# Folding the last tile's residual input into its base PSUM accumulation ahead of the matmuls

A Trainium2 kernel in raw Bass, reviewed for correctness before it was run.

## The reference

~~~python
import numpy as np
import jax
import jax.numpy as jnp
def _softmax(x, axis=-1):
    return jax.nn.softmax(x, axis=axis)
def _gelu(x):
    return jax.nn.gelu(x, approximate=True)
def _silu(x):
    return jax.nn.silu(x)
def _sigmoid(x):
    return jax.nn.sigmoid(x)
def _layernorm(x, axis=-1, eps=1e-05):
    m = jnp.mean(x, axis=axis, keepdims=True)
    v = jnp.var(x, axis=axis, keepdims=True)
    return (x - m) / jnp.sqrt(v + eps)
def _scatter_add(tgt, idx, src, axis=0):
    return tgt.at[idx].add(src)
def _segment_sum(src, seg, n):
    return jax.ops.segment_sum(src, seg, n)
kernel_name = 'mk_cond_resid_d1_seqx_r8_9592f3'
def setup_inputs(seed: int=0):
    np.random.seed(seed)
    _w = jnp.asarray
    def _rec_inputs():
        import jax
        import jax.numpy as jnp
        _rk = jax.random.key(seed)
        x = -0.000125 + 0.9999 * jax.random.normal(jax.random.fold_in(_rk, 1), (64, 32, 512), jnp.float32)
        _lenS = 32 - jax.random.randint(jax.random.fold_in(_rk, 7), (64,), 0, max(1, 32 // 4) + 1, jnp.int32)
        _lenS2 = 32 - jax.random.randint(jax.random.fold_in(_rk, 8), (64,), 0, max(1, 32 // 4) + 1, jnp.int32)
        itok_B_0_7 = jax.random.randint(jax.random.fold_in(_rk, 11), (64,), 0, 8, jnp.int32)
        return (x, itok_B_0_7)
    x, itok_B_0_7 = _rec_inputs()
    def _L0_cond_setup():
        import jax, jax.numpy as jnp
        import numpy as np
        TOP_K = 2
        LANG_BIAS = 5.0
        SCALING = 32.0 / 16.0
        LANGUAGE_PAD_ID = -1
        key = jax.random.key(seed)
        ks = jax.random.split(key, 6)
        B, T, D, O, E, R = (4, 256, 512, 512, 8, 16)
        x = jax.random.normal(ks[0], (B, T, D), dtype=jnp.float32)
        language_ids = jax.random.randint(ks[1], (B,), 0, E).astype(jnp.int64)
        W = jax.random.normal(ks[2], (O, D), dtype=jnp.float32) * (1.0 / np.sqrt(D))
        Wr = jax.random.normal(ks[3], (E, D), dtype=jnp.float32) * (1.0 / np.sqrt(D))
        A = jax.random.normal(ks[4], (E, R, D), dtype=jnp.float32) * (1.0 / np.sqrt(D))
        Bm = jax.random.normal(ks[5], (O, R), dtype=jnp.float32) * 0.0
        Bm = jnp.broadcast_to(Bm, (E, O, R)) + jax.random.normal(ks[5], (E, O, R), dtype=jnp.float32) * 0.02
        return {'x': x, 'language_ids': language_ids, 'W': W, 'Wr': Wr, 'A': A, 'B': Bm}
    _L0_cond_all = _L0_cond_setup()
    _L0_cond_in = {k: v for k, v in _L0_cond_all.items() if k in ('W', 'Wr', 'A', 'B')}
    del _L0_cond_all
    return {'x': x, 'itok_B_0_7': itok_B_0_7, 'L0_cond_W': _L0_cond_in['W'], 'L0_cond_Wr': _L0_cond_in['Wr'], 'L0_cond_A': _L0_cond_in['A'], 'L0_cond_B': _L0_cond_in['B']}
def reference(x, itok_B_0_7, L0_cond_W, L0_cond_Wr, L0_cond_A, L0_cond_B):
    import jax
    import jax.numpy as jnp
    def _L0_cond_ref(x, language_ids, W, Wr, A, B):
        import jax, jax.numpy as jnp
        import numpy as np
        TOP_K = 2
        LANG_BIAS = 5.0
        SCALING = 32.0 / 16.0
        LANGUAGE_PAD_ID = -1
        base = jnp.einsum('btd,od->bto', x, W)
        E = Wr.shape[0]
        logits = jnp.einsum('btd,ed->bte', x.astype(jnp.float32), Wr.astype(jnp.float32))
        expert_targets = language_ids
        valid = expert_targets >= 0
        tgt = jnp.where(valid, expert_targets, 0)
        bias = jax.nn.one_hot(tgt, E, dtype=logits.dtype) * LANG_BIAS
        bias = jnp.where(valid[:, None], bias, 0.0)
        logits = logits + bias[:, None, :]
        topw, topi = jax.lax.top_k(logits, TOP_K)
        weights = jax.nn.softmax(topw, axis=-1)
        gates = jnp.sum(jax.nn.one_hot(topi, E, dtype=weights.dtype) * weights[..., None], axis=-2)
        gates = gates.astype(x.dtype)
        h = jnp.einsum('btd,erd->bter', x, A)
        lora_out = jnp.einsum('bter,bte,eor->bto', h, gates, B)
        return base + SCALING * lora_out
    x = x + _L0_cond_ref(x, itok_B_0_7, L0_cond_W, L0_cond_Wr, L0_cond_A, L0_cond_B)
    return x
_drawn_inputs = setup_inputs
def setup_inputs(seed=0):
    import zlib
    import numpy as np
    out = dict(_drawn_inputs(seed))
    spreads = {}
    factors = {'L0_cond_Wr': 5.002}
    for name, (base, spread) in spreads.items():
        noise = np.random.default_rng([zlib.crc32(name.encode()), seed]).standard_normal(out[name].shape)
        drawn = base * np.exp(spread * noise) if base else spread * noise
        out[name] = jnp.asarray(drawn.astype(out[name].dtype))
    for name, factor in factors.items():
        out[name] = (out[name] * factor).astype(out[name].dtype)
    return out
~~~

## The kernel before

This version passed the check below.

~~~python
import concourse.bass as bass
from concourse import mybir
from contextlib import ExitStack
FP32 = mybir.dt.float32
FP32R = mybir.dt.float32r
BF16 = mybir.dt.bfloat16
I32 = mybir.dt.int32
U32 = mybir.dt.uint32
ALU = mybir.AluOpType
ACT = mybir.ActivationFunctionType
P = 128
SEQS, SEQ_LEN, D = 64, 32, 512
O = 512
E, R = 8, 16
TOKENS = SEQS * SEQ_LEN
TILES = TOKENS // P
KC = D // P
BANK = 512
ER = E * R
BASE = O // 2
REST = O - BASE
HEADS = REST + ER + E
SLOTS = 3
LANG_BIAS = 5.0
SCALING = 2.0
WARM_UP = 9
WIDTH = HEADS + BASE
FIRST = (0, 1)
FIRST_X = len(FIRST) * P
IDS = 4
GROUPS = 4
GROUPED = GROUPS * SLOTS
def cond_resid_program(nc: bass.Bass, first: bass.AP, xT: bass.AP, x: bass.AP,
                       b: bass.AP, out: bass.AP):
    ctx = ExitStack()
    with ctx:
        def sb(name, shape, dt=FP32):
            return ctx.enter_context(nc.sbuf_tensor(name, shape, dt))
        def ps(name):
            return ctx.enter_context(nc.psum_tensor(name, [P, BANK], FP32))
        def sem(name):
            return ctx.enter_context(nc.semaphore(name))
        first_sb = sb("first_sb", [P, KC, FIRST_X + IDS + WIDTH])
        xT_sb = sb("xT_sb", [P, TILES - len(FIRST), KC * P])
        x_sb = sb("x_sb", [P, TILES, D])
        out_sb = sb("out_sb", [P, TILES, O])
        w_hi = sb("w_hi", [P, KC, WIDTH], FP32R)
        w_lo = sb("w_lo", [P, KC, WIDTH], FP32R)
        b_sb = sb("b_sb", [ER, O])
        b_hi = sb("b_hi", [ER, O], FP32R)
        b_lo = sb("b_lo", [ER, O], FP32R)
        expert = sb("expert", [P, E], I32)
        bias = sb("bias", [P, E])
        ident = sb("ident", [P, P])
        x_hi = sb("x_hi", [P, SLOTS, KC * P], FP32R)
        x_lo = sb("x_lo", [P, SLOTS, KC * P], FP32R)
        gh = [sb(f"gh{s}", [P, ER]) for s in range(SLOTS)]
        ghT_hi = [sb(f"ghT_hi{s}", [ER, P], FP32R) for s in range(SLOTS)]
        ghT_lo = [sb(f"ghT_lo{s}", [ER, P], FP32R) for s in range(SLOTS)]
        logits = sb("logits", [P, E])
        top = sb("top", [P, E])
        top_at = sb("top_at", [P, E], U32)
        top_atf = sb("top_atf", [P, 2])
        e2 = sb("e2", [P, 1])
        den = sb("den", [P, 1])
        rden = sb("rden", [P, 1])
        second = sb("second", [P, E])
        gate = sb("gate", [P, E])
        base_ps = [ps(f"base_ps{s}") for s in range(SLOTS)]
        heads_ps = [ps(f"heads_ps{s}") for s in range(SLOTS)]
        ghT_ps = ps("ghT_ps")
        warm_ps = ps("warm_ps")
        x_landed = sem("x_landed")
        xT_third = sem("xT_third")
        xT_group = sem("xT_group")
        x_group = sem("x_group")
        xT_last = sem("xT_last")
        x_last = sem("x_last")
        wh_landed = sem("wh_landed")
        wb_landed = sem("wb_landed")
        chunk_landed = [sem(f"chunk_landed{k}") for k in range(1, KC)]
        b_landed = sem("b_landed")
        out_stored = sem("out_stored")
        ident_zeroed = sem("ident_zeroed")
        ident_made = sem("ident_made")
        expert_made = sem("expert_made")
        bias_made = sem("bias_made")
        wh_hi_made = sem("wh_hi_made")
        w_hi_made = sem("w_hi_made")
        w_lo_made = sem("w_lo_made")
        b_hi_made = sem("b_hi_made")
        b_lo_made = sem("b_lo_made")
        chunk_hi_made = sem("chunk_hi_made")
        chunk_lo_made = sem("chunk_lo_made")
        x_hi_made = sem("x_hi_made")
        x_lo_made = sem("x_lo_made")
        heads_done = sem("heads_done")
        base_done = sem("base_done")
        logits_made = sem("logits_made")
        top_made = sem("top_made")
        top_at_made = sem("top_at_made")
        top_atf_made = sem("top_atf_made")
        e2_made = sem("e2_made")
        den_made = sem("den_made")
        rden_made = sem("rden_made")
        second_made = sem("second_made")
        gate_made = sem("gate_made")
        gh_made = sem("gh_made")
        transposed = sem("transposed")
        ghT_hi_made = sem("ghT_hi_made")
        ghT_lo_made = sem("ghT_lo_made")
        lora_heads_done = sem("lora_heads_done")
        lora_base_done = sem("lora_base_done")
        heads_read = sem("heads_read")
        out_made = sem("out_made")
        heads_cols, base_cols, all_cols = slice(0, HEADS), slice(HEADS, WIDTH), slice(0, WIDTH)
        chunks = [slice(k * P, (k + 1) * P) for k in range(KC)]
        first_x = [first_sb[:, k, 0:FIRST_X].rearrange("p (t c) -> p t c", c=P) for k in range(KC)]
        ids_at = FIRST_X
        ids_sb = first_sb[:, 0, ids_at:ids_at + 1].bitcast(I32)
        w_sb = first_sb[:, :, FIRST_X + IDS:]
        w = first[:, :, FIRST_X + IDS:]
        block = ctx.enter_context(nc.Block())
        @block.sync
        def _(sp):
            def load(dst, src, t, n, landed):
                sp.dma_start(dst[:, bass.ds(t, n), :], src[:, bass.ds(t, n), :]).then_inc(landed, 16)
            def store(t, n):
                sp.dma_start(out[:, bass.ds(t, n), :], out_sb[:, bass.ds(t, n), :]).then_inc(out_stored, 16)
            def load_xT(t, n, landed):
                load(xT_sb, xT, t - len(FIRST), n, landed)
            sp.dma_start(first_sb[:, 0, 0:FIRST_X + IDS], first[:, 0, 0:FIRST_X + IDS]).then_inc(x_landed, 16)
            sp.dma_start(w_sb[:, 0, base_cols], w[:, 0, base_cols]).then_inc(wb_landed, 16)
            for k in range(2, KC):
                sp.dma_start(first_sb[:, k, :], first[:, k, :]).then_inc(chunk_landed[k - 1], 16)
            load_xT(2, 1, xT_third)
            sp.dma_start(b_sb[:, :], b).then_inc(b_landed, 16)
            load_xT(3, SLOTS, xT_group)
            load(x_sb, x, 0, SLOTS, x_group)
            with sp.Fori(0, GROUPS - 2) as g:
                sp.wait_ge(xT_group, 16 * g + 16)
                sp.wait_ge(x_group, 16 * g + 16)
                load_xT(SLOTS * g + 3 + SLOTS, SLOTS, xT_group)
                load(x_sb, x, SLOTS * g + SLOTS, SLOTS, x_group)
            sp.wait_ge(x_group, 16 * (GROUPS - 1))
            load(x_sb, x, GROUPED - SLOTS, SLOTS, x_group)
            load_xT(GROUPED, TILES - GROUPED, xT_last)
            load(x_sb, x, GROUPED, TILES - GROUPED, x_last)
            with sp.Fori(0, GROUPS) as g:
                sp.wait_ge(out_made, SLOTS * g + SLOTS)
                store(SLOTS * g, SLOTS)
            for t in range(GROUPED, TILES - 2):
                sp.wait_ge(out_made, t + 1)
                store(t, 1)
            for t in range(TILES - 2, TILES):
                sp.wait_ge(heads_read, t + 1)
                sp.dma_start(out[:, t, BASE:O], out_sb[:, t, BASE:O]).then_inc(out_stored, 16)
                sp.wait_ge(out_made, t + 1)
                sp.dma_start(out[:, t, 0:BASE], out_sb[:, t, 0:BASE]).then_inc(out_stored, 16)
            sp.wait_ge(out_stored, 16 * (GROUPS + TILES - 2 - GROUPED + 4))
        @block.gpsimd
        def _(pool):
            nc.gpsimd.memset(ident[:, :], 0.0).then_inc(ident_zeroed, 1)
            nc.gpsimd.iota(expert[:, :], pattern=[[1, E]], base=0, channel_multiplier=0).then_inc(expert_made, 1)
            pool.wait_ge(ident_zeroed, 1)
            nc.gpsimd.affine_select(out=ident[:, :], in_=ident[:, :], compare_op=ALU.not_equal, fill=1.0, base=0,
                                    pattern=[[-1, P]], channel_multiplier=1).then_inc(ident_made, 1)
            def x_lower(t, s):
                pool.wait_ge(x_hi_made, t - 1)
                nc.gpsimd.tensor_tensor(x_lo[:, s, :], xT_sb[:, t - len(FIRST), :], x_hi[:, s, :].bitcast(FP32),
                                        ALU.subtract).then_inc(x_lo_made, 1)
            def chunk_lower(k, tiles):
                nc.gpsimd.tensor_tensor(x_lo[:, tiles, chunks[k]], first_x[k][:, tiles, :],
                                        x_hi[:, tiles, chunks[k]].bitcast(FP32), ALU.subtract).then_inc(chunk_lo_made, 1)
            for k in range(KC):
                pool.wait_ge(chunk_hi_made, k + 1)
                if k == 1:
                    chunk_lower(k, slice(0, 1))
                    chunk_lower(k, slice(1, 2))
                else:
                    chunk_lower(k, slice(0, 2))
            pool.wait_ge(b_lo_made, 1)
            x_lower(2, 2)
            with pool.Fori(0, GROUPS) as g:
                for j in range(3, 3 + SLOTS):
                    x_lower(SLOTS * g + j, j % SLOTS)
            for t in range(3 + GROUPED, TILES):
                x_lower(t, t % SLOTS)
        @block.scalar
        def _(act):
            def chunk_upper(k):
                nc.scalar.activation(x_hi[:, 0:2, chunks[k]], first_x[k], ACT.Copy).then_inc(chunk_hi_made, 1)
            def w_upper(k, cols):
                nc.scalar.activation(w_hi[:, k, cols], w_sb[:, k, cols], ACT.Copy).then_inc(w_hi_made, 1)
            def x_upper(t, s, landed, count):
                act.wait_ge(landed, count)
                if not (isinstance(t, int) and t < SLOTS):
                    act.wait_ge(base_done, t - SLOTS + 1)
                nc.scalar.activation(x_hi[:, s, :], xT_sb[:, t - len(FIRST), :], ACT.Copy).then_inc(x_hi_made, 1)
            def ghT_upper(t, s, src=ghT_ps):
                act.wait_ge(transposed, t + 1)
                nc.scalar.activation(ghT_hi[s][:, :], src[:, 0:P], ACT.Copy).then_inc(ghT_hi_made, 1)
            def exponential(t):
                act.wait_ge(top_made, t + 1)
                nc.scalar.activation(e2[:, :], top[:, 0:1], ACT.Exp, scale=-1.0,
                                     bias=top[:, 1:2]).then_inc(e2_made, 1)
            act.dma_start(w_sb[:, 0, heads_cols], w[:, 0, heads_cols]).then_inc(wh_landed, 16)
            act.dma_start(first_sb[:, 1, :], first[:, 1, :]).then_inc(chunk_landed[0], 16)
            act.wait_ge(x_landed, 16)
            chunk_upper(0)
            act.wait_ge(wb_landed, 16)
            w_upper(0, base_cols)
            for k in range(1, KC):
                act.wait_ge(chunk_landed[k - 1], 16)
                chunk_upper(k)
                w_upper(k, base_cols if k == 1 else all_cols)
            x_upper(2, 2, xT_third, 16)
            act.wait_ge(b_landed, 16)
            nc.scalar.activation(b_hi[:, :], b_sb[:, :], ACT.Copy).then_inc(b_hi_made, 1)
            exponential(0)
            def step(t, j, landed, count):
                x_upper(t + 1, (j + 1) % SLOTS, landed, count)
                ghT_upper(t - 1, (j - 1) % SLOTS)
                exponential(t)
            exponential(1)
            ghT_upper(0, 0)
            with act.Fori(0, GROUPS - 1) as g:
                for j in range(2, 2 + SLOTS):
                    step(SLOTS * g + j, j, xT_group, 16 * g + 16)
            for t in range(GROUPED - 1, TILES - 1):
                step(t, t, xT_last, 16)
            exponential(TILES - 1)
            ghT_upper(TILES - 2, (TILES - 2) % SLOTS)
            ghT_upper(TILES - 1, (TILES - 1) % SLOTS, warm_ps)
        @block.vector
        def _(dve):
            def ghT_lower(t, s, src=ghT_ps):
                dve.wait_ge(ghT_hi_made, t + 1)
                nc.vector.tensor_tensor(ghT_lo[s][:, :], src[:, 0:P], ghT_hi[s][:, :].bitcast(FP32),
                                        ALU.subtract).then_inc(ghT_lo_made, 1)
            def best_two(t, s):
                dve.wait_ge(heads_done, t + 1)
                nc.vector.tensor_tensor(logits[:, :], heads_ps[s][:, HEADS - E:HEADS], bias[:, :],
                                        ALU.add).then_inc(logits_made, 1)
                dve.wait_ge(bias_made, 1)
                dve.wait_ge(logits_made, t + 1)
                nc.vector.max(top[:, :], logits[:, :]).then_inc(top_made, 1)
                dve.wait_ge(bias_made, 1)
                dve.wait_ge(top_made, t + 1)
                nc.vector.max_index(top_at[:, :], top[:, :], logits[:, :]).then_inc(top_at_made, 1)
                dve.wait_ge(top_at_made, t + 1)
                nc.vector.tensor_copy(top_atf[:, :], top_at[:, 0:2]).then_inc(top_atf_made, 1)
                dve.wait_ge(e2_made, t + 1)
                nc.vector.tensor_scalar(den[:, :], e2[:, :], 1.0, 1.0 / SCALING, ALU.add, ALU.mult).then_inc(den_made, 1)
            def gates(t):
                dve.wait_ge(top_atf_made, t + 1)
                nc.vector.tensor_scalar(second[:, :], expert[:, :], top_atf[:, 1:2], e2[:, :],
                                        ALU.is_equal, ALU.mult).then_inc(second_made, 1)
                dve.wait_ge(den_made, t + 1)
                nc.vector.reciprocal(rden[:, :], den[:, :]).then_inc(rden_made, 1)
                dve.wait_ge(second_made, t + 1)
                nc.vector.scalar_tensor_tensor(gate[:, :], expert[:, :], top_atf[:, 0:1], second[:, :],
                                               ALU.is_equal, ALU.add).then_inc(gate_made, 1)
            def gated(t, s):
                dve.wait_ge(rden_made, t + 1)
                dve.wait_ge(gate_made, t + 1)
                nc.vector.scalar_tensor_tensor(
                    gh[s][:, :].rearrange("p (e r) -> p e r", r=R),
                    heads_ps[s][:, REST:REST + ER].rearrange("p (e r) -> p e r", r=R), rden[:, :],
                    gate[:, :].rearrange("p (e a) -> p e a", a=1).to_broadcast([P, E, R]),
                    ALU.mult, ALU.mult).then_inc(gh_made, 1)
            def out_rest(t, s, landed, count):
                dve.wait_ge(lora_heads_done, t + 1)
                dve.wait_ge(landed, count)
                nc.vector.tensor_tensor(out_sb[:, t, BASE:O], heads_ps[s][:, 0:REST], x_sb[:, t, BASE:O],
                                        ALU.add).then_inc(heads_read, 1)
            def out_base(t, s):
                dve.wait_ge(lora_base_done, t + 1)
                nc.vector.tensor_tensor(out_sb[:, t, 0:BASE], base_ps[s][:, 0:BASE], x_sb[:, t, 0:BASE],
                                        ALU.add).then_inc(out_made, 1)
            def step(t, j, landed, count):
                s, before = j % SLOTS, (j - 1) % SLOTS
                ghT_lower(t - 1, before)
                best_two(t, s)
                gates(t)
                gated(t, s)
                out_rest(t - 1, before, landed, count)
                out_base(t - 1, before)
            def w_lower(k, cols):
                nc.vector.tensor_tensor(w_lo[:, k, cols], w_sb[:, k, cols], w_hi[:, k, cols].bitcast(FP32),
                                        ALU.subtract).then_inc(w_lo_made, 1)
            def heads_upper(k):
                nc.vector.tensor_copy(w_hi[:, k, heads_cols], w_sb[:, k, heads_cols]).then_inc(wh_hi_made, 1)
            dve.wait_ge(wh_landed, 16)
            heads_upper(0)
            dve.wait_ge(wh_hi_made, 1)
            w_lower(0, heads_cols)
            dve.wait_ge(w_hi_made, 1)
            w_lower(0, base_cols)
            dve.wait_ge(expert_made, 1)
            dve.wait_ge(x_landed, 16)
            nc.vector.tensor_scalar(bias[:, :], expert[:, :], ids_sb, LANG_BIAS, ALU.is_equal,
                                    ALU.mult).then_inc(bias_made, 1)
            dve.wait_ge(chunk_landed[0], 16)
            heads_upper(1)
            dve.wait_ge(wh_hi_made, 2)
            w_lower(1, heads_cols)
            dve.wait_ge(w_hi_made, 2)
            w_lower(1, base_cols)
            for k in range(2, KC):
                dve.wait_ge(w_hi_made, k + 1)
                w_lower(k, heads_cols)
                w_lower(k, base_cols)
            dve.wait_ge(b_hi_made, 1)
            nc.vector.tensor_tensor(b_lo[:, :], b_sb[:, :], b_hi[:, :].bitcast(FP32),
                                    ALU.subtract).then_inc(b_lo_made, 1)
            best_two(0, 0)
            gates(0)
            gated(0, 0)
            best_two(1, 1)
            ghT_lower(0, 0)
            gates(1)
            gated(1, 1)
            out_rest(0, 0, x_group, 16)
            out_base(0, 0)
            step(2, 2, x_group, 16)
            step(3, 3, x_group, 16)
            with dve.Fori(1, GROUPS) as g:
                for j in range(1, 1 + SLOTS):
                    step(SLOTS * g + j, j, x_group, 16 * g + 16)
            for t in range(GROUPED + 1, TILES - 2):
                step(t, t, x_last, 16)
            t0, t1, t2 = range(TILES - 3, TILES)
            s0, s1, s2 = t0 % SLOTS, t1 % SLOTS, t2 % SLOTS
            ghT_lower(t0, s0)
            best_two(t1, s1)
            gates(t1)
            gated(t1, s1)
            out_rest(t0, s0, x_last, 16)
            out_base(t0, s0)
            best_two(t2, s2)
            ghT_lower(t1, s1)
            gates(t2)
            gated(t2, s2)
            out_rest(t1, s1, x_last, 16)
            out_base(t1, s1)
            ghT_lower(t2, s2, warm_ps)
            out_rest(t2, s2, x_last, 16)
            out_base(t2, s2)
        @block.tensor
        def _(pe):
            def product(dst, s, cols, k, n, last_n=2):
                xs = x_lo if n == 2 else x_hi
                ws = w_lo if n == 1 else w_hi
                return nc.tensor.matmul(dst, xs[:, s, chunks[k]], ws[:, k, cols],
                                        start=(k == 0 and n == 0), stop=(k == KC - 1 and n == last_n))
            def heads_product(s, k, n, last_n=2):
                return product(heads_ps[s][:, 0:HEADS], s, heads_cols, k, n, last_n)
            def base_product(s, k, n):
                return product(base_ps[s][:, 0:BASE], s, base_cols, k, n)
            def heads(s, ks):
                for k in ks:
                    for n in range(3):
                        last = heads_product(s, k, n)
                return last
            def base(s, ks):
                for k in ks:
                    for n in range(3):
                        last = base_product(s, k, n)
                return last
            def transpose(t, s, dst=ghT_ps):
                pe.wait_ge(gh_made, t + 1)
                nc.tensor.transpose(dst[:, 0:P], gh[s][:, :], ident[:, :]).then_inc(transposed, 1)
            def lora(t, s, heads_done_only=False):
                halves = ((heads_ps[s][:, 0:REST], slice(BASE, O), lora_heads_done),
                          (base_ps[s][:, 0:BASE], slice(0, BASE), lora_base_done))
                pe.wait_ge(ghT_hi_made, t + 1)
                for bs in (b_hi, b_lo):
                    for dst, cols, _ in halves:
                        nc.tensor.matmul(dst, ghT_hi[s][:, :], bs[:, cols], start=False, stop=False,
                                         skip_group_check=True)
                pe.wait_ge(ghT_lo_made, t + 1)
                for dst, cols, done in halves:
                    last = nc.tensor.matmul(dst, ghT_lo[s][:, :], b_hi[:, cols], start=False, stop=True,
                                            skip_group_check=True)
                    if done is lora_heads_done or not heads_done_only:
                        last.then_inc(done, 1)
            def tile_ready(t):
                pe.wait_ge(x_hi_made, t - 1)
                pe.wait_ge(x_lo_made, t - 1)
                if not (isinstance(t, int) and t < SLOTS):
                    pe.wait_ge(out_made, t - SLOTS + 1)
            def step(t, j):
                s, before = j % SLOTS, (j - 1) % SLOTS
                tile_ready(t)
                heads(s, (0, 1, 2))
                transpose(t - 1, before)
                heads(s, (3,)).then_inc(heads_done, 1)
                base(s, (0, 1, 2))
                lora(t - 1, before)
                base(s, (3,)).then_inc(base_done, 1)
            ones = nc.const_aps.tensor(1.0, [P, P], BF16)
            ones_moving = nc.const_aps.tensor(1.0, [P, BANK], BF16)
            def warm(times):
                for _ in range(times):
                    nc.tensor.matmul(warm_ps[:, :], ones, ones_moving, start=True, stop=True)
            warm(WARM_UP)
            pe.wait_ge(chunk_hi_made, 1)
            pe.wait_ge(wh_hi_made, 1)
            for t in FIRST:
                heads_product(t, 0, 0)
            pe.wait_ge(w_hi_made, 1)
            for t in FIRST:
                base_product(t, 0, 0)
            pe.wait_ge(chunk_lo_made, 1)
            for t in FIRST:
                heads_product(t, 0, 2)
                base_product(t, 0, 2)
            pe.wait_ge(w_lo_made, 1)
            for t in FIRST:
                heads_product(t, 0, 1)
            pe.wait_ge(w_lo_made, 2)
            for t in FIRST:
                base_product(t, 0, 1)
            for k in range(1, KC):
                pe.wait_ge(chunk_hi_made, k + 1)
                if k == 1:
                    pe.wait_ge(wh_hi_made, 2)
                else:
                    pe.wait_ge(w_hi_made, k + 1)
                for t in FIRST:
                    heads_product(t, k, 0)
                if k == 1:
                    pe.wait_ge(w_hi_made, 2)
                for t in FIRST:
                    base_product(t, k, 0)
                if k == 1:
                    for t in FIRST:
                        pe.wait_ge(chunk_lo_made, t + 2)
                        heads_product(t, 1, 2)
                        base_product(t, 1, 2)
                else:
                    pe.wait_ge(chunk_lo_made, k + 2)
                    for t in FIRST:
                        heads_product(t, k, 2, last_n=1)
                    if k < KC - 1:
                        for t in FIRST:
                            base_product(t, k, 2)
                pe.wait_ge(w_lo_made, 2 * k + 1)
                for t in FIRST:
                    last = heads_product(t, k, 1, last_n=1)
                    if k == KC - 1:
                        last.then_inc(heads_done, 1)
                pe.wait_ge(w_lo_made, 2 * k + 2)
                for t in FIRST:
                    base_product(t, k, 1)
                    if k == KC - 1:
                        base_product(t, k, 2).then_inc(base_done, 1)
            pe.wait_ge(x_hi_made, 1)
            for k in range(KC):
                for n in range(2):
                    heads_product(2, k, n)
            pe.wait_ge(x_lo_made, 1)
            heads_product(2, 0, 2)
            pe.wait_ge(ident_made, 1)
            transpose(0, 0)
            for k in range(1, KC):
                last = heads_product(2, k, 2)
            last.then_inc(heads_done, 1)
            base(2, (0, 1))
            pe.wait_ge(b_lo_made, 1)
            lora(0, 0)
            transpose(1, 1)
            base(2, (2, 3)).then_inc(base_done, 1)
            lora(1, 1)
            step(3, 3)
            with pe.Fori(0, GROUPS - 1) as g:
                for j in range(4, 4 + SLOTS):
                    step(SLOTS * g + j, j)
            for t in range(GROUPED + 1, TILES - 2):
                step(t, t)
            t0, t1, t2 = range(TILES - 3, TILES)
            s0, s1, s2 = t0 % SLOTS, t1 % SLOTS, t2 % SLOTS
            tile_ready(t1)
            heads(s1, (0, 1, 2))
            transpose(t0, s0)
            heads(s1, (3,)).then_inc(heads_done, 1)
            tile_ready(t2)
            heads(s2, (0, 1))
            lora(t0, s0)
            heads(s2, (2, 3)).then_inc(heads_done, 1)
            transpose(t1, s1)
            base(s1, range(KC)).then_inc(base_done, 1)
            base(s2, (0,))
            lora(t1, s1)
            transpose(t2, s2, warm_ps)
            base(s2, (1, 2))
            lora(t2, s2, heads_done_only=True)
            base(s2, (3,)).then_inc(lora_base_done, 1)
def kernel(x, itok_B_0_7, L0_cond_W, L0_cond_Wr, L0_cond_A, L0_cond_B):
    import numpy as np
    import concourse.bacc as bacc
    from concourse.bass_utils import run_bass_kernel_spmd
    x, W, Wr, A, B = (np.asarray(a) for a in (x, L0_cond_W, L0_cond_Wr, L0_cond_A, L0_cond_B))
    tokens = x.reshape(P, TILES, KC, P)
    weights = np.concatenate([W[BASE:], A.reshape(ER, D), Wr, W[:BASE]]).reshape(WIDTH, KC, P).transpose(2, 1, 0)
    xT = tokens.transpose(3, 1, 2, 0)
    ahead = len(FIRST)
    first_x = xT[:, :ahead].transpose(0, 2, 1, 3).reshape(P, KC, FIRST_X)
    ids = np.asarray(itok_B_0_7).astype(np.int32).reshape(SEQS).repeat(P // SEQS).view(np.float32)
    ids = np.broadcast_to(ids.reshape(P, 1, 1), (P, KC, IDS))
    arrays = {
        "in_first": np.concatenate([first_x, ids, weights], axis=2),
        "in_xT": np.ascontiguousarray(xT[:, ahead:]).reshape(P, TILES - ahead, KC * P),
        "in_x": np.ascontiguousarray(tokens).reshape(P, TILES, D),
        "in_b": np.ascontiguousarray(B.transpose(0, 2, 1)).reshape(ER, O),
    }
    nc = bacc.Bacc("TRN2", target_bir_lowering=False, num_devices=1)
    args = [nc.dram_tensor(name, a.shape, mybir.dt.from_np(a.dtype), kind="ExternalInput").ap()
            for name, a in arrays.items()]
    args.append(nc.dram_tensor("out", (P, TILES, O), FP32, kind="ExternalOutput").ap())
    cond_resid_program(nc, *args)
    r = run_bass_kernel_spmd(nc, [arrays], core_ids=[0])
    return r.results[0]["out"].reshape(SEQS, SEQ_LEN, O)
~~~

## The change

The last tile's residual add for the base columns sits at the tail of the kernel. This version moves it off the tail by having the Scalar engine copy the tile's x values into its base PSUM bank while TensorE is still busy with earlier work. The last tile's base matmuls then run without a start flag, so they accumulate onto those values. The Vector engine's final step becomes a plain copy from PSUM to SBUF instead of an add with a second operand.

~~~diff
--- before.py
+++ after.py
@@ -112,8 +112,9 @@
         lora_heads_done = sem("lora_heads_done")
         lora_base_done = sem("lora_base_done")
         heads_read = sem("heads_read")
         out_made = sem("out_made")
+        last_x_placed = sem("last_x_placed")
         heads_cols, base_cols, all_cols = slice(0, HEADS), slice(HEADS, WIDTH), slice(0, WIDTH)
         chunks = [slice(k * P, (k + 1) * P) for k in range(KC)]
         first_x = [first_sb[:, k, 0:FIRST_X].rearrange("p (t c) -> p t c", c=P) for k in range(KC)]
         ids_at = FIRST_X
@@ -228,11 +229,16 @@
                 for j in range(2, 2 + SLOTS):
                     step(SLOTS * g + j, j, xT_group, 16 * g + 16)
             for t in range(GROUPED - 1, TILES - 1):
                 step(t, t, xT_last, 16)
-            exponential(TILES - 1)
-            ghT_upper(TILES - 2, (TILES - 2) % SLOTS)
-            ghT_upper(TILES - 1, (TILES - 1) % SLOTS, warm_ps)
+            last = TILES - 1
+            act.wait_ge(x_last, 16)
+            act.wait_ge(out_made, last - SLOTS + 1)
+            nc.scalar.activation(base_ps[last % SLOTS][:, 0:BASE], x_sb[:, last, 0:BASE],
+                                 ACT.Copy).then_inc(last_x_placed, 1)
+            exponential(last)
+            ghT_upper(last - 1, (last - 1) % SLOTS)
+            ghT_upper(last, last % SLOTS, warm_ps)
         @block.vector
         def _(dve):
             def ghT_lower(t, s, src=ghT_ps):
                 dve.wait_ge(ghT_hi_made, t + 1)
@@ -345,9 +351,10 @@
             out_rest(t1, s1, x_last, 16)
             out_base(t1, s1)
             ghT_lower(t2, s2, warm_ps)
             out_rest(t2, s2, x_last, 16)
-            out_base(t2, s2)
+            dve.wait_ge(lora_base_done, t2 + 1)
+            nc.vector.tensor_copy(out_sb[:, t2, 0:BASE], base_ps[s2][:, 0:BASE]).then_inc(out_made, 1)
         @block.tensor
         def _(pe):
             def product(dst, s, cols, k, n, last_n=2):
                 xs = x_lo if n == 2 else x_hi
@@ -366,8 +373,15 @@
             def base(s, ks):
                 for k in ks:
                     for n in range(3):
                         last = base_product(s, k, n)
+                return last
+            def base_onto_x(s, ks):
+                for k in ks:
+                    for n in range(3):
+                        last = nc.tensor.matmul(base_ps[s][:, 0:BASE], (x_lo if n == 2 else x_hi)[:, s, chunks[k]],
+                                                (w_lo if n == 1 else w_hi)[:, k, base_cols], start=False,
+                                                stop=(k == KC - 1 and n == 2), skip_group_check=True)
                 return last
             def transpose(t, s, dst=ghT_ps):
                 pe.wait_ge(gh_made, t + 1)
                 nc.tensor.transpose(dst[:, 0:P], gh[s][:, :], ident[:, :]).then_inc(transposed, 1)
@@ -490,14 +504,15 @@
             lora(t0, s0)
             heads(s2, (2, 3)).then_inc(heads_done, 1)
             transpose(t1, s1)
             base(s1, range(KC)).then_inc(base_done, 1)
-            base(s2, (0,))
+            pe.wait_ge(last_x_placed, 1)
+            base_onto_x(s2, (0,))
             lora(t1, s1)
             transpose(t2, s2, warm_ps)
-            base(s2, (1, 2))
+            base_onto_x(s2, (1, 2))
             lora(t2, s2, heads_done_only=True)
-            base(s2, (3,)).then_inc(lora_base_done, 1)
+            base_onto_x(s2, (3,)).then_inc(lora_base_done, 1)
 def kernel(x, itok_B_0_7, L0_cond_W, L0_cond_Wr, L0_cond_A, L0_cond_B):
     import numpy as np
     import concourse.bacc as bacc
     from concourse.bass_utils import run_bass_kernel_spmd
~~~

## The check

The check is the build for the chip, then a run in the instruction-level simulator with its race detector on. The run must end, and the outputs must be finite and agree with the reference within bounds. The ways it can end:

A. it passes
B. a data race: two accesses to the same memory (SBUF, PSUM or DRAM) that nothing orders, a PSUM bank conflict among them
C. a semaphore race: a wait that different increments can meet, or an increment or clear that is not ordered with a wait and can change what the wait sees
D. deadlock or hang: instructions wait on each other for ever, whether the build finds the cycle, the simulator stops, or the run times out
E. NaN or inf turns up in an output or on the way
F. wrong values: finite, but they differ from the reference by more than the check allows
G. a read of memory that was never written or still holds another tile's data, or an access out of bounds
H. the build refuses the kernel: no space, an operand or instruction that the hardware rules do not allow, or a check of the builder such as low-precision accumulation
I. the chip stops the program with an error

## The review, before the run

Numbers: TILES is 16, SLOTS is 3 and GROUPED is 12. The last tile is 15 in slot 0, and the previous user of `base_ps[0]` is tile 12.

**Written bits, the place that deserves the least trust.** A nonzero seed placed by ScalarE survives only if the bank's written bits are set when the first `start=False` matmul arrives. The Trainium skill, "PSUM — Partial Sum Buffer", says that ScalarE writes neither set nor clear these bits. It also says that a matmul without the start flag adds where the bit is set and overwrites where it is clear.
- Tile 12's `base_product(0, 0, 0)` runs with `start=True`. It clears the bank and then sets columns 0:256 in all four quadrants, because the output has 128 partitions.
- Its later products and `lora(12, 0)` use `start=False`, so the bits stay set.
- No other matmul targets `base_ps[0]` before tile 15. The transposes go to `ghT_ps` and `warm_ps`, which are separate banks (eight tensors of 2 KiB fill the eight banks).
- Columns 0:256 are exactly what the seed covers and what `base_onto_x` and `lora` address, so every product adds onto x.
- A stop flag does not clear the bits. The old version already ran `lora` with `start=False` after a stopped base group and passed.

**Seed write against the old tile.** ScalarE waits `out_made >= 15 - 3 + 1 = 13`. The thirteenth increment is `out_base(12)`, which itself waits `lora_base_done >= 13`. All of tile 12's PE writes and its DVE read of the bank are therefore complete. `out_base(13)` and `out_base(14)` use banks 1 and 2, so no bank conflict arises.

**Seed write against the new matmuls.** `pe.wait_ge(last_x_placed, 1)` stands before `base_onto_x(s2, (0,))`. The increment rides on the activation itself. The semaphore has one producer, one increment and one waiter.

**Seed source.** `x_sb[:, 15, 0:BASE]` arrives with the single DMA on `x_last`, and ScalarE waits for 16. Nothing overwrites it later.

**Final read.** DVE waits `lora_base_done >= 16`. `lora(15, heads_done_only=True)` withholds the base increment, and `base_onto_x(s2, (3,)).then_inc(lora_base_done, 1)` supplies it after the last product. The copy increments `out_made` to 16, on which SP's last store waits. The `out_stored` total of 10 DMAs is unchanged.

**Deadlock.**
- ScalarE reaches the new block after `exponential(14)`, which needs `top_made >= 15`.
- DVE runs `best_two(14)` after `out_base(12)`, so `out_made >= 13` already holds there.
- PE has issued tile 14's heads, `transpose(13)` and the other producers before it waits on `last_x_placed`.
- The seed needs nothing that PE issues after that wait.
- `exponential(15)` and `ghT_upper(14)` come after the seed, and PE needs them only for `lora(14)` and `transpose(15)`, which also follow.

**Algebra.** `base_onto_x` keeps the three split products per chunk: hi·hi, hi·lo and lo·hi. Chunks 0, (1, 2) and 3 each appear once, and the three LoRA terms are added between. x enters once, since the final `out_base` is replaced by `tensor_copy`. `out_rest` still adds x to the other half.

**Legality.** The seed is a 4-byte write to PSUM of 256 columns in one bank. `skip_group_check=True` covers the missing start, as in `lora`, and the last product carries stop. The operands are the same FP32R tiles as in `product`.

**Numerics.** The Copy has fp32 input and fp32 output. Adding x first changes only the rounding order in fp32.

**Slots elsewhere.** The seed reads `x_sb` and does not touch `x_hi` or `x_lo`, and their reuse chain through `base_done` is unchanged. Tile 15 never incremented `base_done`, and nobody waits for it.

The remaining doubt is whether the simulator leaves the bits alone on a ScalarE write.

Chances: A 90%, B 2%, C 1%, D 1%, E 0.5%, F 4%, G 0.5%, H 1%, I 0%.

Forecast: A

## The result

The version passed the check. It also gave the right result on a Trainium2 chip.

## An earlier try

An earlier version of this change failed with a data race:

~~~text
PsumBankConflict: PSUM bank conflict (core 0): Activation READ(base_ps0) and the earlier DVE READ(base_ps0) both use PSUM bank 0, partitions 0-31, and nothing orders them: the earlier instruction is DVE instruction #204 and engine Activation is only synchronized with DVE instructions through #202. Two engines may not access one 2048-byte PSUM bank within the same 32-partition quadrant at the same time, reads included and whether or not their bytes overlap (here partitions 0-127 on DVE and 0-127 on Activation): the bank is one single-ported RAM per partition and the hardware does not arbitrate. On trn2 the NEFF runs to completion and NRT reports TRAINIUM_NC_ERROR_TYPE_PSUM_COLLISION (NRT_EXEC_COMPLETED_WITH_ERR, code 1004), a colliding read can return corrupted data and a colliding Activation or DVE write is mostly dropped; measured for every pairing of a PE write, an Activation read or write and a DVE read or write in one block, clean across quadrants and across banks. Order the two with a semaphore wait, or put them on different banks. (neuron-cc's scheduler fences such pairs, in a pass concourse does not run; Tile serializes the accesses to each PSUM bank.)
[cut]
~~~

From that version to this one:

~~~diff
--- before.py
+++ after.py
@@ -114,7 +114,6 @@
         heads_read = sem("heads_read")
         out_made = sem("out_made")
         last_x_placed = sem("last_x_placed")
-        last_right_made = sem("last_right_made")
         heads_cols, base_cols, all_cols = slice(0, HEADS), slice(HEADS, WIDTH), slice(0, WIDTH)
         chunks = [slice(k * P, (k + 1) * P) for k in range(KC)]
         first_x = [first_sb[:, k, 0:FIRST_X].rearrange("p (t c) -> p t c", c=P) for k in range(KC)]
@@ -158,8 +157,6 @@
                 sp.wait_ge(heads_read, t + 1)
                 sp.dma_start(out[:, t, BASE:O], out_sb[:, t, BASE:O]).then_inc(out_stored, 16)
                 sp.wait_ge(out_made, t + 1)
-                if t == TILES - 1:
-                    sp.wait_ge(last_right_made, 1)
                 sp.dma_start(out[:, t, 0:BASE], out_sb[:, t, 0:BASE]).then_inc(out_stored, 16)
             sp.wait_ge(out_stored, 16 * (GROUPS + TILES - 2 - GROUPED + 4))
         @block.gpsimd
@@ -241,9 +238,6 @@
             exponential(last)
             ghT_upper(last - 1, (last - 1) % SLOTS)
             ghT_upper(last, last % SLOTS, warm_ps)
-            act.wait_ge(lora_base_done, last + 1)
-            nc.scalar.activation(out_sb[:, last, BASE // 2:BASE], base_ps[last % SLOTS][:, BASE // 2:BASE],
-                                 ACT.Copy).then_inc(last_right_made, 1)
         @block.vector
         def _(dve):
             def ghT_lower(t, s, src=ghT_ps):
@@ -359,7 +353,7 @@
             ghT_lower(t2, s2, warm_ps)
             out_rest(t2, s2, x_last, 16)
             dve.wait_ge(lora_base_done, t2 + 1)
-            nc.vector.tensor_copy(out_sb[:, t2, 0:BASE // 2], base_ps[s2][:, 0:BASE // 2]).then_inc(out_made, 1)
+            nc.vector.tensor_copy(out_sb[:, t2, 0:BASE], base_ps[s2][:, 0:BASE]).then_inc(out_made, 1)
         @block.tensor
         def _(pe):
             def product(dst, s, cols, k, n, last_n=2):
~~~

## Which parts matter

Each of these was run through the same check:

- the change without its part at lines 232 to 234 (from `exponential(TILES - 1)`) of the kernel before: deadlocked ("DeadlockException: Deadlock detected! / simulate(): machine quiescent with 41 timeline(s) still parked — deadlock: /   core 0 I-1078: parked on DeviceAcquire { device: Engine { engine: PE, component: WAIT_STAGE }, role: OTHER, parts: DeviceParts { mask: 65535, mode: 0 } }")
- the change without its part at lines 349 to 349 (from `out_base(t2, s2)`) of the kernel before: gave wrong values ("output 0 (64, 32, 512): relative error 1.243e-01 (under 2e-2 is asked for); farthest at (43, 15, 79): -9.349727630615234 for -5.189621925354004")
- the change without its part at lines 494 to 499 (from `base(s2, (0,))`) of the kernel before: failed with a data race ("PsumBankConflict: PSUM bank conflict (core 0): PE WRITE(base_ps0) and the earlier Activation WRITE(base_ps0) both use PSUM bank 0, partitions 0-31, and nothing orders them: the earlier instruction is Activation instruction #55 and engine PE is only synchronized with Activation instructions through #54. Two engines may not access one 2048-byte PSUM bank within the same 32-partition quadrant at the same time, reads included and whether or not their bytes overlap (here partitions 0-127 on Activation and 0-127 on PE): the bank is one single-ported RAM per pa")

## Why

**The seed survives because of the state of the bank.** The last tile is 15, in slot 0, and the previous user of `base_ps[0]` is tile 12. Tile 12's first base product starts the bank, and its 128 by 256 output sets the written bits on exactly the columns the seed covers. Nothing else starts that bank before tile 15, and a ScalarE write does not touch the bits (the Trainium skill, "PSUM — Partial Sum Buffer"). So every product in `base_onto_x`, issued with `start=False`, adds onto x.

The run that kept `out_base(t2, s2)` confirms this. Its worst element is (43, 15, 79), token 43*32+15 = 1391 = 86*16+15, so it lies in tile 15, in a base column. The value is about -4.16 away from the reference, as expected if x is counted twice. A lost seed would have let that `out_base` give the right answer. Restoring a start flag while keeping the wait would lose x, because the final `tensor_copy` adds none. That slip was not run by itself.

**Seed before the products.** `pe.wait_ge(last_x_placed, 1)` stands ahead of `base_onto_x(s2, (0,))`, and the activation carries the increment. With that hunk left out, PE writes `base_ps0` with only Activation instructions through #54 ordered before it, while the seed is #55. The check reports a bank conflict. That run also restored the started products, so their effect on the values was not seen.

**Old tile before the seed.** `act.wait_ge(out_made, last - SLOTS + 1)` asks for 13. The thirteenth increment is `out_base(12)`, which itself waited for `lora(12, 0)`. The same order also follows from `exponential(14)`: it waits for `best_two(14)`, which the Vector engine runs after `out_base(12)`. Whether the explicit wait is needed was not run, nor was the `x_last` wait.

**No cycle.** In code order, PE issues tile 15's heads, `lora(13)`, `transpose(14)` and tile 14's base, then waits on `last_x_placed`. It issues `lora(14)` and `transpose(15)` afterwards. ScalarE places the seed after `exponential(14)` and before `exponential(15)`, so the seed needs nothing that PE holds behind the wait.

Placing the seed after `ghT_upper(last, last % SLOTS, warm_ps)` would close a cycle. ScalarE would wait for `transpose(15)`, which PE issues only after the seed. That was not run. With the ScalarE hunk left out, `last_x_placed` has no producer, and the run ended in a deadlock; the one parked instruction the message names waits to acquire PE's `WAIT_STAGE`.

**One reader at the end.** The earlier try split the final copy: the Vector engine took the left half of the columns, and ScalarE took the right half after the same `lora_base_done` count. Both started from one PE increment, and nothing ordered them against each other. Two reads of disjoint columns in one bank still conflict, and the tool refused it. Now a single `tensor_copy` reads all 256 columns, and ScalarE does not touch that bank after the seed.

No timing is shown, so whether the change is faster is not settled.

## On a chip

A simulator pass leaves open whether silicon keeps the written bits through a ScalarE write as the simulator models them. The Trainium skill, "PSUM — Partial Sum Buffer", reports that behaviour as measured, and the right result on a Trainium2 chip agrees with it. How often the chip run was repeated is not shown.

## The review in hindsight

The forecast was right. The deciding step was following `base_ps[0]` back to tile 12 and finding the bits set over exactly columns 0:256, together with the wait on `last_x_placed`. The run that counted x twice settles the doubt the review left about ScalarE writes.

There is one small gap. Under the final read it covers only the Vector engine's read of the bank and never states that ScalarE has no later access to that bank. The earlier try failed at that very place, and the ScalarE code after the seed shows only `exponential` and `ghT_upper` on other buffers.

## What to carry to other kernels

When an engine seeds a PSUM bank for matmuls without a start flag, find the last instruction that cleared that bank's written bits (a started matmul, or a transpose of 1- or 2-byte elements, which clears them whatever its flag) and check that the bits set from then on cover the seed's columns and quadrants. A nonzero seed is safe only where the bits are known to be set. Then check that the increment on the seed reaches a wait ahead of the first accumulating matmul, and that the evacuation no longer adds the seeded value. Do not split the evacuation of one bank between ScalarE and VectorE within the same 32-partition quadrant without ordering them, because even reads of disjoint columns conflict there.
